# A change to a kernel

A Trainium2 kernel in raw Bass. Each change is traced through the code before it is run; then its result is given, and at the end why.

## The inputs

From the reference program:

~~~python
kernel_name = 'mk_cond_resid_d2_seqx_r2_2d6c65'
~~~

The reference program's inputs, by name, type and shape:

~~~text
x: float32 [16, 512, 512]
cond_1024: float32 [16, 512]
L0_cond_base_up: float32 [512, 512]
L0_cond_base_down: float32 [512, 512]
L0_cond_ln_gamma: float32 [512]
L0_cond_ln_beta: float32 [512]
L0_cond_W1: float32 [512, 512]
L0_cond_bias1: float32 [512]
L0_cond_W2: float32 [512, 16384]
L0_cond_bias2: float32 [16384]
L1_cond_Wx: float32 [512, 512]
L1_cond_Wh: float32 [512, 512]
L1_cond_b: float32 [512]
~~~

## The kernel

This version passes the check below. Parts that the changes do not touch are left out, as marked.

~~~python
from contextlib import ExitStack
import concourse.bass as bass
from concourse import mybir
P = 128
F32 = mybir.dt.float32
F32R = mybir.dt.float32r
BF16 = mybir.dt.bfloat16
U32 = mybir.dt.uint32
ALU = mybir.AluOpType
ACT = mybir.ActivationFunctionType
AX = mybir.AxisListType
RANK = 8
LN_EPS = 1e-5
PARTS = 3
GROUPS = 2
REPS = 2
HI, LO = 0, 1
PASSES = ((HI, HI), (HI, LO), (LO, HI))
BULK_BANKS = 6
BANK_XT = (0, 1, 3, 0)
BANK_Y = (2, 4, 1, 2)
BANK_U = 5
BANK_MID = (3, 4, 0, 1)
BANK_V = 2
BANK_OUT = (5, 3, 4, 0)
BANK_XW = (1, 2, 5, 3)
def portions(costs, slots):
    total, out, i, at = sum(costs), [], 0, 0.0
    for n in range(slots):
        first = i
        while i < len(costs) and at + costs[i] / 2 <= total * (n + 1) / slots:
            at += costs[i]
            i += 1
        out.append((first, i if n < slots - 1 else len(costs)))
    return out
def dense_items(kt, rank):
    main = [[(m, k, p) for k in range(kt) for p in range(len(PASSES))] for m in range(kt)]
    low = [[(m, g, -1 - w) for g in range(GROUPS) for w in (HI, LO)] for m in range(kt)]
    if rank:
        items = main[0] + main[1][:6] + low[0] + main[1][6:] + low[1]
    else:
        items = main[0][:9] + main[1][:9] + main[0][9:] + main[1][9:]
    for m in range(2, kt):
        items += main[m] + (low[m] if rank else [])
    return items
SLOT_XT = (0, 4)
SLOT_Y = (1, 5)
SLOT_U = (2, 6)
SLOT_MID = (6, 14)
SLOT_V = (14, 16)
SLOT_OUT = (16, 24)
SLOT_XW = (24, 32)
def build(nc: bass.Bass, x, cond, down, up, gamma, beta, w1, bias1, w2, bias2, wx, wh, b, y):
    B, T, D = x.shape
    KT = D // P
    TC = 512 // B
    NC = T // TC
    HT = KT // 2
    COLS = B * TC
    JB = P // TC
    JT = B // JB
    GB = B // GROUPS
    GC = GB * TC
    QUARTER = D * RANK
    W2C = P * RANK
    assert COLS == 512 and GB * RANK * REPS == P and NC % 2 == 0 and KT == JT == 4 and TC == 32
    with ExitStack() as ctx:
        def sb(name, shape, dt=F32):
            return ctx.enter_context(nc.sbuf_tensor(name, shape, dt))
        def psum(name, shape, dt=F32):
            return ctx.enter_context(nc.psum_tensor(name, shape, dt))
        def sem(name):
            return ctx.enter_context(nc.semaphore(name))
        down_s = sb("down_s", [P, 2, KT, D], F32R)
        up_s = sb("up_s", [P, 2, KT, D], F32R)
        wx_s = sb("wx_s", [P, 2, KT, D], F32R)
        wh_s = sb("wh_s", [P, PARTS, KT, D], BF16)
        a2_s = sb("a2_s", [P, 2, KT, GROUPS, P], F32R)
        b1_s = sb("b1_s", [P, 2, KT, GROUPS, P], F32R)
        b2_s = sb("b2_s", [P, 2, GROUPS, D], F32R)
        a1_s = sb("a1_s", [P, 2, GROUPS, D], F32R)
        RING = 5
        work = sb("work", [P, RING + 1, KT * 512])
        x1 = work[:, 0:2, :].rearrange("p s (k n) -> p s k n", k=KT)
        xw = work[:, 2:4, :].rearrange("p s (k n) -> p s k n", k=KT)
        xn = work[:, 4, :].rearrange("p (j n) -> p j n", j=JT)
        yn = work[:, 5, :].rearrange("p (j n) -> p j n", j=JT)
        stage = sb("stage", [P, 2, KT, D])
        act_s = sb("act_s", [P, 2, KT, COLS], F32R)
        mid_s = sb("mid_s", [P, 2, KT, COLS], F32R)
        gel = sb("gel", [P, 2, COLS])
        rank = sb("rank", [P, COLS])
# ... lines 93 to 110 left out
        vT = sb("vT", [P, 4, KT])
# ... lines 112 to 114 left out
        R = [rec[:, f, 0:HT * 4 * B].rearrange("p (m j b) -> p m j b", m=HT, j=4) for f in range(2)]
        bulk = psum("bulk", [P, BULK_BANKS, 512])
# ... lines 117 to 142 left out
        h0_done = sem("h0_done")
        y_tr = sem("y_tr")
        x_tr = sem("x_tr")
        u_mm = sem("u_mm")
        mid_mm = sem("mid_mm")
        v_mm = sem("v_mm")
        out_mm = sem("out_mm")
        xw_mm = sem("xw_mm")
        rec_mm = sem("rec_mm")
        y_done = sem("y_done")
        xhi_done = sem("xhi_done")
        xlo_done = sem("xlo_done")
        rank_sel = sem("rank_sel")
        rank_rnd = sem("rank_rnd")
        rank_done = sem("rank_done")
        gel_done = sem("gel_done")
        mid_done = sem("mid_done")
        x1_part = sem("x1_part")
        x1_done = sem("x1_done")
        x1hi_done = sem("x1hi_done")
        x1lo_done = sem("x1lo_done")
        xw_done = sem("xw_done")
        z_done = sem("z_done")
        tanh_done = sem("tanh_done")
        rem_done = sem("rem_done")
        h_done = sem("h_done")
        xw_placed = sem("xw_placed")
        sum_done = sem("sum_done")
        w2_v = w2.rearrange("(k p) n -> p k n", p=P)
        W2_TILES = [(q, dt) for q in (2, 3, 1, 0) for dt in range(KT)]
        def need(eng, s, n):
            if not isinstance(n, int) or n > 0:
                eng.wait_ge(s, n)
        def dma_x(eng, c, j):
            for i in range(JB):
                eng.dma_start(xn[i * TC:(i + 1) * TC, j, :],
                              x[j * JB + i, bass.ds(c * TC, TC), :]).then_inc(x_in[j], 16)
        block = ctx.enter_context(nc.Block())
        def plan(rank, slots):
            items = dense_items(KT, rank)
            parts = portions([1 if p >= 0 else 0.5 for _, _, p in items], slots[1] - slots[0])
            ends = {max(i for i, it in enumerate(items) if it[0] == m): m for m in range(KT)}
            starts = {min(i for i, it in enumerate(items) if it[0] == m): m for m in range(KT)}
            at = {m: slots[0] + next(n for n, (a, z) in enumerate(parts) if a <= i < z) for i, m in ends.items()}
            return items, parts, starts, ends, at
        MID, OUT, XW = plan(True, SLOT_MID), plan(True, SLOT_OUT), plan(False, SLOT_XW)
        MID_AT, OUT_AT, XW_AT = MID[-1], OUT[-1], XW[-1]
        def tile_at(at, t):
            return [m for m in range(KT) if at[m] == t]
        def run_chunks(eng, chunk):
            chunk(-1, 0, recur=False, y_on=False)
            chunk(0, 0, y_on=False)
            with eng.Fori(0, (NC - 2) // 2) as i:
                chunk(i * 2 + 1, 1)
                chunk(i * 2 + 2, 0)
            chunk(NC - 1, 1, bulk_on=False)
            chunk(NC, 0, recur=False, bulk_on=False)
        @block.sync
        def _(sp):
            sp.dma_start(cn[:, 0, :], cond).then_inc(cond_in, 16)
            for v, vec in enumerate((gamma, beta, bias1, b)):
                sp.dma_start(vecs[v * KT:(v + 1) * KT, :], vec.rearrange("(k p) -> k p", p=P)).then_inc(vec_in, 16)
            for q in range(4):
                sp.dma_start(bias2T[:, q], bias2[q * QUARTER:(q + 1) * QUARTER].rearrange(
                    "(k p r) -> p k r", p=P, r=RANK)).then_inc(small_in, 16)
            sp.dma_start(work[:, RING - 1, :].rearrange("p (k n) -> p k n", k=KT),
                         w1.rearrange("(k p) n -> p k n", p=P)).then_inc(w1_in, 16)
            def load_w2(n):
                q, dt = W2_TILES[n // 2]
                if n == RING - 1:
                    sp.wait_ge(hT_mm, 1)
                if n >= RING:
                    sp.wait_ge(row_mm, n - RING + 1)
                c0 = q * QUARTER + dt * W2C + n % 2 * 512
                sp.dma_start(work[:, n % RING, :].rearrange("p (k n) -> p k n", k=KT),
                             w2_v[:, :, c0:c0 + 512]).then_inc(w2_in[n % RING], 16)
            for n in range(RING - 1):
                load_w2(n)
            for n, w in enumerate((down, up)):
                sp.dma_start(stage[:, n], w.rearrange("(k p) n -> p k n", p=P)).then_inc(stage_in[n], 16)
            for n in range(RING - 1, 2 * RING):
                load_w2(n)
            for n, w in enumerate((wx, wh)):
                if n == 0:
                    sp.wait_ge(stage_used, 1)
                else:
                    sp.wait_ge(up_tr, KT)
                sp.dma_start(stage[:, n], w.rearrange("(k p) n -> p k n", p=P)).then_inc(stage_in[n], 16)
            for n in range(2 * RING, 2 * len(W2_TILES)):
                load_w2(n)
            sp.wait_ge(row_mm, 2 * len(W2_TILES) - 2)
            for j in range(JT):
                dma_x(sp, 0, j)
            def next_x(c):
                sp.wait_ge(x_tr, c * KT)
                for j in range(JT):
                    dma_x(sp, c, j)
            def store_y(c):
                for j in range(JT):
                    sp.wait_ge(y_done, c * JT + j + 1)
                    for i in range(JB):
                        sp.dma_start(y[j * JB + i, bass.ds(c * TC, TC), :],
                                     yn[i * TC:(i + 1) * TC, j, :]).then_inc(y_out[j], 16)
            next_x(1)
            next_x(2)
            with sp.Fori(0, NC - 3) as c:
                next_x(c + 3)
                store_y(c)
            for c in range(NC - 3, NC):
                store_y(c)
            for j in range(JT):
                sp.wait_ge(y_out[j], 16 * JB * NC)
        @block.gpsimd
        def _(pool):
            nc.gpsimd.memset(ident[:], 0.0).then_inc(pool_set, 1)
            nc.gpsimd.memset(mask_b[:], 1.0).then_inc(pool_set, 1)
            pool.wait_ge(pool_set, 2)
            nc.gpsimd.affine_select(out=ident[:], in_=ident[:], compare_op=ALU.not_equal, fill=1.0, base=0,
                                    pattern=[[-1, P]], channel_multiplier=1).then_inc(pool_set, 1)
            for rep in range(REPS):
                m = mask_b[:, rep, :]
                base = -rep * GB * RANK
                nc.gpsimd.affine_select(out=m, in_=m, compare_op=ALU.is_ge, fill=0.0, base=base,
                                        pattern=[[-RANK, GB]], channel_multiplier=1).then_inc(pool_set, 1)
                pool.wait_ge(pool_set, 4 + 2 * rep)
                nc.gpsimd.affine_select(out=m, in_=m, compare_op=ALU.is_ge, fill=0.0, base=RANK - 1 - base,
                                        pattern=[[RANK, GB]], channel_multiplier=-1).then_inc(pool_set, 1)
            def chunk(c, par, recur=True, bulk_on=True, y_on=True):
                if not recur:
                    return
                for t in range(TC):
                    n = c * TC + t
                    if t == 0:
                        need(pool, x1lo_done, (c + 1) * KT)
                    pool.wait_ge(tanh_done, 2 * n + 2)
                    xs = x1[:, par].rearrange("p k (b t) -> p k b t", t=TC)[:, :, :, t]
                    nc.gpsimd.tensor_tensor(xs, xs, hf[:, t % 4], ALU.add).then_inc(sum_done, 1)
            run_chunks(pool, chunk)
        @block.scalar
        def _(act):
            act.wait_ge(chain, 5)
            nc.scalar.activation(ln[:, 4:5], ln[:, 3:4], ACT.Sqrt).then_inc(sqrt_done, 1)
            act.wait_ge(hT_mm, 1)
            act.wait_ge(vT_done, 1)
            for m in range(KT):
                last = nc.scalar.activation(hT[:, m, :], bulk[:, 1, m * B:(m + 1) * B], ACT.Gelu,
                                            bias=vT[:, 2, m:m + 1])
            last.then_inc(hT_done, 1)
            for n in range(2 * len(W2_TILES)):
                act.wait_ge(row_mm, n + 1)
                if n >= 4:
                    act.wait_ge(fac_mm, n // 2 - 1)
                nc.scalar.copy(wrow[:, n // 2 % 2, n % 2 * 512:n % 2 * 512 + 512],
                               bulk[0:B, 2 + n % 2, :]).then_inc(row_done, 1)
            def place(par, t, f):
                nc.scalar.activation(R[f][:, :, 3, :],
                                     xw[:, par].rearrange("p k (b t) -> p k b t", t=TC)[:, f * HT:(f + 1) * HT, :, t],
                                     ACT.Copy).then_inc(xw_placed, 1)
            def chunk(c, par, recur=True, bulk_on=True, y_on=True):
                nxt, np_ = c + 1, 1 - par if recur else par
                for t in range(TC):
                    for f in range(2) if recur else ():
                        n = c * TC + t
                        half = slice(f * HT, (f + 1) * HT)
                        act.wait_ge(z_done, 2 * n + f + 1)
                        nc.scalar.activation(hs[:, half, 0, :], z[:, half], ACT.Tanh)
                        if f == 0 and not (isinstance(n, int) and n < 4):
                            act.wait_ge(sum_done, n - 3)
                        nc.scalar.activation(hf[:, t % 4, half], z[:, half], ACT.Tanh).then_inc(tanh_done, 1)
                        if t + 1 < TC:
                            place(par, t + 1, f)
                    if bulk_on and SLOT_XT[0] <= t < SLOT_XT[1]:
                        k = t - SLOT_XT[0]
                        act.wait_ge(x_tr, nxt * KT + k + 1)
                        if k == 0:
                            need(act, xw_mm, nxt * KT)
                        nc.scalar.copy(act_s[:, HI, k], bulk[:, BANK_XT[k], :]).then_inc(xhi_done, 1)
                    if y_on and SLOT_Y[0] <= t < SLOT_Y[1]:
                        j = t - SLOT_Y[0]
                        act.wait_ge(y_tr, (c - 1) * JT + j + 1)
                        nc.scalar.copy(yn[:, j, :], bulk[:, BANK_Y[j], :]).then_inc(y_done, 1)
                    if y_on and recur and t == TC - 1:
                        for j in range(JT):
                            act.wait_ge(y_out[j], 16 * JB * c)
                    if not bulk_on:
                        continue
                    for m in tile_at(MID_AT, t):
                        act.wait_ge(mid_mm, nxt * KT + m + 1)
                        need(act, mid_done, nxt * KT + m - 1)
                        if m == 0:
                            need(act, out_mm, nxt * KT)
                        nc.scalar.activation(gel[:, m % 2], bulk[:, BANK_MID[m], :], ACT.Gelu)
                        nc.scalar.activation(mid_s[:, HI, m], bulk[:, BANK_MID[m], :],
                                             ACT.Gelu).then_inc(gel_done, 1)
                    for m in tile_at(OUT_AT, t - 1):
                        act.wait_ge(x1_done, nxt * KT + m + 1)
                        nc.scalar.copy(act_s[:, HI, m], x1[:, np_, m]).then_inc(x1hi_done, 1)
                    for m in tile_at(XW_AT, t):
                        act.wait_ge(xw_mm, nxt * KT + m + 1)
                        nc.scalar.activation(xw[:, np_, m], bulk[:, BANK_XW[m], :], ACT.Identity,
                                             bias=vT[:, 3, m:m + 1]).then_inc(xw_done, 1)
                if bulk_on:
                    for f in range(2):
                        if recur:
                            act.wait_ge(z_done, 2 * TC * (c + 1) - 1 + f)
                        act.wait_ge(xw_done, nxt * KT + (f + 1) * HT)
                        place(np_, 0, f)
            run_chunks(act, chunk)
        @block.vector
        def _(dve):
            links = [0]
            def link(ins):
                links[0] += 1
                ins.then_inc(chain, 1)
                dve.wait_ge(chain, links[0])
            dve.wait_ge(cond_in, 16)
            link(nc.vector.tensor_reduce(ln[:, 0:1], cn[:, 0, :], AX.X, ALU.add))
            link(nc.vector.tensor_scalar(ln[:, 1:2], ln[:, 0:1], 1.0 / D, None, ALU.mult))
            link(nc.vector.tensor_scalar(cn[:, 1, :], cn[:, 0, :], ln[:, 1:2], None, ALU.subtract))
            link(nc.vector.tensor_tensor_reduce(out=gel[0:B, 0, :], in0=cn[:, 1, :], in1=cn[:, 1, :], scale=1.0,
                                                scalar=0.0, op0=ALU.mult, op1=ALU.add, accum_out=ln[:, 2:3]))
            link(nc.vector.tensor_scalar(ln[:, 3:4], ln[:, 2:3], 1.0 / D, LN_EPS, ALU.mult, ALU.add))
            dve.wait_ge(sqrt_done, 1)
            link(nc.vector.reciprocal(ln[:, 5:6], ln[:, 4:5]))
            link(nc.vector.tensor_scalar(ln[:, 6:7], ln[:, 5:6], ln[:, 5:6], ln[:, 3:4], ALU.mult, ALU.mult))
            link(nc.vector.tensor_scalar(ln[:, 7:8], ln[:, 6:7], -0.5, 1.5, ALU.mult, ALU.add))
            link(nc.vector.tensor_scalar(ln[:, 6:7], ln[:, 7:8], ln[:, 5:6], None, ALU.mult))
            link(nc.vector.tensor_scalar(cn[:, 1, :], cn[:, 1, :], ln[:, 6:7], None, ALU.mult))
            dve.wait_ge(vec_tr, 1)
            nc.vector.tensor_copy(vT[:], bulk[:, 2, 0:4 * KT].rearrange("p (v k) -> p v k", v=4)).then_inc(vT_done, 1)
            dve.wait_ge(cond_tr, 1)
            dve.wait_ge(vT_done, 1)
            dve.wait_ge(small_in, 64)
            for k in range(KT):
                last = nc.vector.tensor_scalar(cT[:, k, :], bulk[:, 0, k * B:(k + 1) * B], vT[:, 0, k:k + 1],
                                               vT[:, 1, k:k + 1], ALU.mult, ALU.add)
            last.then_inc(cT_done, 1)
            h0 = bulk[:, 0, KT * B:2 * KT * B].rearrange("p (k b) -> p k b", k=KT)
# ... lines 381 to 394 left out
            def split(dst, n):
                link(nc.vector.tensor_copy(dst[:, HI], stage[:, n]))
                nc.vector.tensor_tensor(dst[:, LO], stage[:, n], dst[:, HI].bitcast(F32),
                                        ALU.subtract).then_inc(stage_used, 1)
            def factor(n):
# ... lines 400 to 414 left out
                else:
                    dst = (a1_s if q == 0 else b2_s)[:, :, :, dt * P:(dt + 1) * P]
                    src = bulk[:, 4 + n % 2, 0:GROUPS * P].rearrange("p (g n) -> p g n", g=GROUPS)
                    dve.wait_ge(fac_tr, (n % 8) - 3 if n < 8 else (n - 12) + 5)
                link(nc.vector.tensor_copy(dst[:, HI], src))
                nc.vector.tensor_tensor(dst[:, LO], src, dst[:, HI].bitcast(F32), ALU.subtract).then_inc(fac_split, 1)
            dve.wait_ge(stage_in[0], 16)
            split(down_s, 0)
# ... lines 423 to 430 left out
            dve.wait_ge(stage_in[0], 32)
            split(wx_s, 0)
            for n in range(4, 6):
                factor(n)
# ... lines 435 to 440 left out
            link(nc.vector.tensor_tensor(wh_s[:, 2], stage[:, 1], wh_s[:, 1], ALU.subtract))
            for n in range(8, len(W2_TILES)):
                factor(n)
            def chunk(c, par, recur=True, bulk_on=True, y_on=True):
                nxt, np_ = c + 1, 1 - par if recur else par
                for t in range(TC):
                    if recur:
                        n = c * TC + t
                        for f in range(2):
                            dve.wait_ge(rec_mm, 2 * n + f + 1)
                            nc.vector.tensor_reduce(z[:, f * HT:(f + 1) * HT], R[f].rearrange("p m j b -> p m b j"),
                                                    AX.X, ALU.add).then_inc(z_done, 1)
                        for f in range(2):
                            half = slice(f * HT, (f + 1) * HT)
                            dve.wait_ge(tanh_done, 2 * n + f + 1)
                            nc.vector.tensor_tensor(hs[:, half, 1, :], hf[:, t % 4, half], hs[:, half, 0, :],
                                                    ALU.subtract)
                            nc.vector.tensor_tensor(hrem[:, half], hf[:, t % 4, half], hs[:, half, 0, :],
                                                    ALU.subtract).then_inc(rem_done, 1)
                            dve.wait_ge(rem_done, 2 * n + f + 1)
                            nc.vector.tensor_tensor(hs[:, half, 2, :], hrem[:, half], hs[:, half, 1, :],
                                                    ALU.subtract).then_inc(h_done, 1)
                    if not bulk_on:
                        continue
                    if SLOT_XT[0] <= t < SLOT_XT[1]:
                        k = t - SLOT_XT[0]
                        dve.wait_ge(xhi_done, nxt * KT + k + 1)
                        nc.vector.tensor_tensor(act_s[:, LO, k], bulk[:, BANK_XT[k], :],
                                                act_s[:, HI, k].bitcast(F32), ALU.subtract).then_inc(xlo_done, 1)
                    for e, last_slot, mm, bank in ((0, SLOT_U[1] - 1, u_mm, BANK_U), (1, SLOT_V[1] - 1, v_mm, BANK_V)):
                        if t == last_slot:
                            dve.wait_ge(mm, nxt + 1)
                            nc.vector.tensor_copy(seen[:], bulk[:, bank, 0:1])
                            nc.vector.copy_predicated(rank[:], mask[:], bulk[:, bank, :]).then_inc(rank_sel, 1)
                        if t == last_slot + 1:
                            dve.wait_ge(rank_sel, 2 * nxt + e + 1)
                            nc.vector.tensor_copy(rank_hi[:], rank[:]).then_inc(rank_rnd, 1)
                            dve.wait_ge(rank_rnd, 2 * nxt + e + 1)
                            if e == 0:
                                need(dve, out_mm, nxt * KT)
                            else:
                                dve.wait_ge(mid_mm, (nxt + 1) * KT)
                            nc.vector.scalar_tensor_tensor(out=rank_s[:], in0=rank_hi[:].bitcast(F32),
                                                           scalar=negsel[:, 0:1], in1=rank[:], op0=ALU.mult,
                                                           op1=ALU.add).then_inc(rank_done, 1)
                    for m in tile_at(MID_AT, t - 1):
                        dve.wait_ge(gel_done, nxt * KT + m + 1)
                        nc.vector.tensor_tensor(mid_s[:, LO, m], gel[:, m % 2], mid_s[:, HI, m].bitcast(F32),
                                                ALU.subtract).then_inc(mid_done, 1)
                    for m in tile_at(OUT_AT, t):
                        dve.wait_ge(out_mm, nxt * KT + m + 1)
                        if m == 0:
                            need(dve, y_tr, c * JT)
                        nc.vector.scalar_tensor_tensor(out=x1[:, np_, m], in0=act_s[:, LO, m].bitcast(F32), scalar=2.0,
                                                       in1=bulk[:, BANK_OUT[m], :], op0=ALU.mult,
                                                       op1=ALU.add).then_inc(x1_part, 1)
                        dve.wait_ge(x1_part, nxt * KT + m + 1)
                        nc.vector.scalar_tensor_tensor(out=x1[:, np_, m], in0=act_s[:, HI, m].bitcast(F32), scalar=2.0,
                                                       in1=x1[:, np_, m], op0=ALU.mult,
                                                       op1=ALU.add).then_inc(x1_done, 1)
                    for m in tile_at(OUT_AT, t - 1):
                        dve.wait_ge(x1hi_done, nxt * KT + m + 1)
                        nc.vector.tensor_tensor(act_s[:, LO, m], x1[:, np_, m], act_s[:, HI, m].bitcast(F32),
                                                ALU.subtract).then_inc(x1lo_done, 1)
            run_chunks(dve, chunk)
        @block.tensor
        def _(pe):
# ... lines 508 to 535 left out
            def turn(n):
                pe.wait_ge(fac_done, n + 1)
                if n >= 2:
                    pe.wait_ge(fac_split, n - 1)
                for g in range(GROUPS):
                    last = nc.tensor.transpose(bulk[:, 4 + n % 2, g * P:(g + 1) * P],
                                               fac[:, n % 2, g].rearrange("p e b r -> p (e b r)"), ident[:])
                last.then_inc(fac_tr, 1)
            def spread(n):
                pe.wait_ge(row_done, 2 * n + 2)
                if n >= 2:
                    pe.wait_ge(fac_done, n - 1)
                wv = wrow[:, n % 2, :].rearrange("b (d r) -> b d r", r=RANK)
                for r in range(RANK):
                    last = nc.tensor.transpose(bulk[:, n % 2, r * B:(r + 1) * B], wv[:, :, r], ident[0:B, 0:B])
                last.then_inc(fac_mm, 1)
# ... lines 552 to 566 left out
            turn(len(W2_TILES) - 1)
            pe.wait_ge(fac_split, len(W2_TILES))
            def rank_in(out_bank, fac_s, src, k):
                for g in range(GROUPS):
                    for p, (a, w) in enumerate(PASSES):
                        last = nc.tensor.matmul(bulk[:, out_bank, g * GC:(g + 1) * GC], fac_s[:, w, k, g, :],
                                                src[:, a, k, g * GC:(g + 1) * GC], start=(k == g == p == 0),
                                                stop=(k == KT - 1 and p == len(PASSES) - 1), skip_group_check=True)
                return last
            def dense(stage_plan, i, banks, w_s, src, rank_f, done):
                items, _, starts, ends, _ = stage_plan
                m, k, p = items[i]
                if p >= 0:
                    a, w = PASSES[p]
                    mm = nc.tensor.matmul(bulk[:, banks[m], :], w_s[:, w, k, m * P:(m + 1) * P], src[:, a, k, :],
                                          start=(i in starts), stop=(i in ends), skip_group_check=True)
                else:
                    mm = nc.tensor.matmul(bulk[:, banks[m], k * GC:(k + 1) * GC],
                                          rank_f[:, -1 - p, k, m * P:(m + 1) * P], rank_s[:, k * GC:(k + 1) * GC],
                                          start=False, stop=(i in ends), skip_group_check=True)
                if i in ends:
                    mm.then_inc(done, 1)
            def quadrant(fo, fi):
                for m in range(HT):
                    for k in range(fi * HT, (fi + 1) * HT):
                        for q in range(PARTS):
                            n = fo * HT + m
                            last = nc.tensor.matmul(R[fo][:, m, 0:PARTS, :], wh_s[:, q, k, n * P:(n + 1) * P],
                                                    hs[:, k, :, :], start=(m == k == q == 0),
                                                    stop=(k == KT - 1 and q == PARTS - 1), skip_group_check=True)
                return last
            def chunk(c, par, recur=True, bulk_on=True, y_on=True):
                nxt, np_ = c + 1, 1 - par if recur else par
                for t in range(TC):
                    if recur:
                        n = c * TC + t
                        need(pe, h_done, 2 * n - 1)
                        pe.wait_ge(xw_placed, 2 * n + 1)
                        quadrant(0, 0)
                        pe.wait_ge(xw_placed, 2 * n + 2)
                        quadrant(1, 0)
                        need(pe, h_done, 2 * n)
                        quadrant(0, 1).then_inc(rec_mm, 1)
                        quadrant(1, 1).then_inc(rec_mm, 1)
                    if bulk_on and SLOT_XT[0] <= t < SLOT_XT[1]:
                        k = t - SLOT_XT[0]
                        if k == 1:
                            need(pe, xw_done, nxt * KT - 3)
                        if k == 2:
                            need(pe, xw_done, nxt * KT)
                        if k == 3:
                            pe.wait_ge(xlo_done, nxt * KT + 1)
                        for j in range(JT):
                            if k == 0:
                                pe.wait_ge(x_in[j], 16 * JB * (nxt + 1))
                            last = nc.tensor.transpose(bulk[:, BANK_XT[k], j * P:(j + 1) * P],
                                                       xn[:, j, k * P:(k + 1) * P], ident[:])
                        last.then_inc(x_tr, 1)
                    if y_on and SLOT_Y[0] <= t < SLOT_Y[1]:
                        j = t - SLOT_Y[0]
                        if j == 0:
                            pe.wait_ge(sum_done, c * TC)
                            if recur:
                                pe.wait_ge(xw_done, c * KT + 2)
                        if j == 2 and bulk_on:
                            pe.wait_ge(xlo_done, nxt * KT + 2)
                        if j == 3:
                            pe.wait_ge(y_done, (c - 1) * JT + 1)
                        for k in range(KT):
                            last = nc.tensor.transpose(bulk[:, BANK_Y[j], k * P:(k + 1) * P],
                                                       x1[:, 1 - par, k, j * P:(j + 1) * P], ident[:])
                        last.then_inc(y_tr, 1)
                    if not bulk_on:
                        continue
                    if SLOT_U[0] <= t < SLOT_U[1]:
                        k = t - SLOT_U[0]
                        pe.wait_ge(xlo_done, nxt * KT + k + 1)
                        last = rank_in(BANK_U, a2_s, act_s, k)
                        if k == KT - 1:
                            last.then_inc(u_mm, 1)
                    if SLOT_MID[0] <= t < SLOT_MID[1]:
                        for i in range(*MID[1][t - SLOT_MID[0]]):
                            m, _, p = MID[0][i]
                            if i in MID[2] and m in (1, 3) and y_on:
                                pe.wait_ge(y_done, (c - 1) * JT + (2 if m == 1 else 3))
                            if p == -1 and m == 0:
                                pe.wait_ge(rank_done, 2 * nxt + 1)
                            dense(MID, i, BANK_MID, down_s, act_s, b2_s, mid_mm)
                    if SLOT_V[0] <= t < SLOT_V[1]:
                        if t == SLOT_V[0] and y_on:
                            pe.wait_ge(y_done, c * JT)
                        for k in (2 * (t - SLOT_V[0]), 2 * (t - SLOT_V[0]) + 1):
                            pe.wait_ge(mid_done, nxt * KT + k + 1)
                            last = rank_in(BANK_V, b1_s, mid_s, k)
                        if t == SLOT_V[1] - 1:
                            last.then_inc(v_mm, 1)
                    if SLOT_OUT[0] <= t < SLOT_OUT[1]:
                        for i in range(*OUT[1][t - SLOT_OUT[0]]):
                            m, _, p = OUT[0][i]
                            if i == 0:
                                pe.wait_ge(rank_sel, 2 * nxt + 1)
                            if p == -1 and m == 0:
                                pe.wait_ge(rank_done, 2 * nxt + 2)
                            dense(OUT, i, BANK_OUT, up_s, mid_s, a1_s, out_mm)
                    if SLOT_XW[0] <= t < SLOT_XW[1]:
                        for i in range(*XW[1][t - SLOT_XW[0]]):
                            m, k, p = XW[0][i]
                            if p == 0 and m == 0:
                                pe.wait_ge(x1lo_done, nxt * KT + k + 1)
                            dense(XW, i, BANK_XW, wx_s, act_s, None, xw_mm)
            run_chunks(pe, chunk)
_INS = ["x", "cond_1024", "L0_cond_base_down", "L0_cond_base_up", "L0_cond_ln_gamma", "L0_cond_ln_beta", "L0_cond_W1",
        "L0_cond_bias1", "L0_cond_W2", "L0_cond_bias2", "L1_cond_Wx", "L1_cond_Wh", "L1_cond_b"]
def kernel(**inputs):
    import numpy as _np
    import concourse.bacc as _bacc
    from concourse import mybir as _mybir
    from concourse.bass_utils import run_bass_kernel_spmd as _run
    nc = _bacc.Bacc("TRN2", target_bir_lowering=False, num_devices=1)
    arrays, args = {}, []
    for name in _INS:
        a = _np.ascontiguousarray(inputs[name])
        arrays[f"in_{name}_dram"] = a
        args.append(nc.dram_tensor(f"in_{name}_dram", a.shape, _mybir.dt.from_np(a.dtype), kind="ExternalInput").ap())
    out = nc.dram_tensor("out_0_dram", inputs["x"].shape, _mybir.dt.float32, kind="ExternalOutput").ap()
    build(nc, *args, out)
    r = _run(nc, [arrays], core_ids=[0])
    return r.results[0]["out_0_dram"]
~~~

## The check

Each version is built for the chip and then run in the instruction-level simulator with its race detector on. The run must end, and the outputs must be finite and agree with the reference within bounds. A version can fail by a data race, a semaphore race, a deadlock, NaN or inf, wrong values, a read of memory that it has not written, or a refusal by the build. The simulator fills memory that was never written with NaN and refuses most reads of bytes that still belong to an earlier tile.

## Change 1, to the kernel above

~~~diff
--- before.py
+++ after.py
@@ -17,21 +17,21 @@
 HI, LO = 0, 1
 PASSES = ((HI, HI), (HI, LO), (LO, HI))
 BULK_BANKS = 6
-BANK_XT = (0, 1, 3, 0)
-BANK_Y = (2, 4, 1, 2)
-BANK_U = 5
-BANK_MID = (3, 4, 0, 1)
-BANK_V = 2
-BANK_OUT = (5, 3, 4, 0)
-BANK_XW = (1, 2, 5, 3)
-def portions(costs, slots):
+BANK_XT = (0, 1, 3, 4)
+BANK_Y = (2, 5, 0, 1)
+BANK_U = 2
+BANK_MID = (3, 4, 5, 0)
+BANK_V = 1
+BANK_OUT = (2, 3, 4, 5)
+BANK_XW = (0, 1, 2, 3)
+def portions(costs, shares):
     total, out, i, at = sum(costs), [], 0, 0.0
-    for n in range(slots):
-        first = i
-        while i < len(costs) and at + costs[i] / 2 <= total * (n + 1) / slots:
+    for n in range(len(shares)):
+        first, end = i, total * sum(shares[:n + 1]) / sum(shares)
+        while i < len(costs) and at + costs[i] / 2 <= end:
             at += costs[i]
             i += 1
-        out.append((first, i if n < slots - 1 else len(costs)))
+        out.append((first, i if n < len(shares) - 1 else len(costs)))
     return out
 def dense_items(kt, rank):
     main = [[(m, k, p) for k in range(kt) for p in range(len(PASSES))] for m in range(kt)]
@@ -43,13 +43,15 @@
     for m in range(2, kt):
         items += main[m] + (low[m] if rank else [])
     return items
-SLOT_XT = (0, 4)
-SLOT_Y = (1, 5)
-SLOT_U = (2, 6)
-SLOT_MID = (6, 14)
-SLOT_V = (14, 16)
-SLOT_OUT = (16, 24)
-SLOT_XW = (24, 32)
+XT_SLOT = (0, 0, 1, 1)
+Y_SLOT = (0, 1, 2, 2)
+U_SLOT = (2, 3, 3, 4)
+V_SLOT = (14, 14, 15, 15)
+MID_SLOTS = (4, (0.5,) + (1,) * 9)
+OUT_SLOTS = (16, (1,) * 9)
+XW_SLOTS = (25, (1,) * 6 + (0.7,))
+XLO_AT = (0, 0, 1, 2)
+XALL_AT = (3, 5, 6, 7)
 def build(nc: bass.Bass, x, cond, down, up, gamma, beta, w1, bias1, w2, bias2, wx, wh, b, y):
     B, T, D = x.shape
     KT = D // P
@@ -157,7 +159,7 @@
         rank_done = sem("rank_done")
         gel_done = sem("gel_done")
         mid_done = sem("mid_done")
-        x1_part = sem("x1_part")
+        x_all = sem("x_all")
         x1_done = sem("x1_done")
         x1hi_done = sem("x1hi_done")
         x1lo_done = sem("x1lo_done")
@@ -178,14 +180,15 @@
                 eng.dma_start(xn[i * TC:(i + 1) * TC, j, :],
                               x[j * JB + i, bass.ds(c * TC, TC), :]).then_inc(x_in[j], 16)
         block = ctx.enter_context(nc.Block())
-        def plan(rank, slots):
+        def plan(rank, first, shares):
             items = dense_items(KT, rank)
-            parts = portions([1 if p >= 0 else 0.5 for _, _, p in items], slots[1] - slots[0])
+            parts = portions([1 if p >= 0 else 0.5 for _, _, p in items], shares)
             ends = {max(i for i, it in enumerate(items) if it[0] == m): m for m in range(KT)}
             starts = {min(i for i, it in enumerate(items) if it[0] == m): m for m in range(KT)}
-            at = {m: slots[0] + next(n for n, (a, z) in enumerate(parts) if a <= i < z) for i, m in ends.items()}
-            return items, parts, starts, ends, at
-        MID, OUT, XW = plan(True, SLOT_MID), plan(True, SLOT_OUT), plan(False, SLOT_XW)
+            at = {m: first + next(n for n, (a, z) in enumerate(parts) if a <= i < z) for i, m in ends.items()}
+            by_slot = {first + n: range(*part) for n, part in enumerate(parts)}
+            return items, by_slot, starts, ends, at
+        MID, OUT, XW = plan(True, *MID_SLOTS), plan(True, *OUT_SLOTS), plan(False, *XW_SLOTS)
         MID_AT, OUT_AT, XW_AT = MID[-1], OUT[-1], XW[-1]
         def tile_at(at, t):
             return [m for m in range(KT) if at[m] == t]
@@ -309,16 +312,14 @@
                         if f == 0 and not (isinstance(n, int) and n < 4):
                             act.wait_ge(sum_done, n - 3)
                         nc.scalar.activation(hf[:, t % 4, half], z[:, half], ACT.Tanh).then_inc(tanh_done, 1)
-                        if t + 1 < TC:
-                            place(par, t + 1, f)
-                    if bulk_on and SLOT_XT[0] <= t < SLOT_XT[1]:
-                        k = t - SLOT_XT[0]
+                    for f in range(2) if recur and t + 1 < TC else ():
+                        place(par, t + 1, f)
+                    for k in tile_at(XT_SLOT, t) if bulk_on else ():
                         act.wait_ge(x_tr, nxt * KT + k + 1)
                         if k == 0:
                             need(act, xw_mm, nxt * KT)
                         nc.scalar.copy(act_s[:, HI, k], bulk[:, BANK_XT[k], :]).then_inc(xhi_done, 1)
-                    if y_on and SLOT_Y[0] <= t < SLOT_Y[1]:
-                        j = t - SLOT_Y[0]
+                    for j in tile_at(Y_SLOT, t - 1) if y_on else ():
                         act.wait_ge(y_tr, (c - 1) * JT + j + 1)
                         nc.scalar.copy(yn[:, j, :], bulk[:, BANK_Y[j], :]).then_inc(y_done, 1)
                     if y_on and recur and t == TC - 1:
@@ -338,15 +339,26 @@
                         act.wait_ge(x1_done, nxt * KT + m + 1)
                         nc.scalar.copy(act_s[:, HI, m], x1[:, np_, m]).then_inc(x1hi_done, 1)
                     for m in tile_at(XW_AT, t):
+                        if m == KT - 1:
+                            continue
                         act.wait_ge(xw_mm, nxt * KT + m + 1)
                         nc.scalar.activation(xw[:, np_, m], bulk[:, BANK_XW[m], :], ACT.Identity,
                                              bias=vT[:, 3, m:m + 1]).then_inc(xw_done, 1)
                 if bulk_on:
-                    for f in range(2):
-                        if recur:
-                            act.wait_ge(z_done, 2 * TC * (c + 1) - 1 + f)
-                        act.wait_ge(xw_done, nxt * KT + (f + 1) * HT)
-                        place(np_, 0, f)
+                    if recur:
+                        act.wait_ge(z_done, 2 * TC * (c + 1) - 1)
+                    act.wait_ge(xw_done, nxt * KT + KT - 1)
+                    place(np_, 0, 0)
+                    if recur:
+                        act.wait_ge(z_done, 2 * TC * (c + 1))
+                    m = KT - 1
+                    nc.scalar.activation(R[1][:, 0:HT - 1, 3, :], xw[:, np_].rearrange(
+                        "p k (b t) -> p k b t", t=TC)[:, HT:m, :, 0], ACT.Copy)
+                    act.wait_ge(xw_mm, nxt * KT + KT)
+                    nc.scalar.activation(R[1][:, HT - 1, 3, :], bulk[:, BANK_XW[m], :].rearrange(
+                        "p (b t) -> p b t", t=TC)[:, :, 0], ACT.Identity, bias=vT[:, 3, m:m + 1]).then_inc(xw_placed, 1)
+                    nc.scalar.activation(xw[:, np_, m], bulk[:, BANK_XW[m], :], ACT.Identity,
+                                         bias=vT[:, 3, m:m + 1]).then_inc(xw_done, 1)
             run_chunks(act, chunk)
         @block.vector
         def _(dve):
@@ -462,12 +474,11 @@
                                                     ALU.subtract).then_inc(h_done, 1)
                     if not bulk_on:
                         continue
-                    if SLOT_XT[0] <= t < SLOT_XT[1]:
-                        k = t - SLOT_XT[0]
+                    for k in tile_at(XLO_AT, t):
                         dve.wait_ge(xhi_done, nxt * KT + k + 1)
                         nc.vector.tensor_tensor(act_s[:, LO, k], bulk[:, BANK_XT[k], :],
                                                 act_s[:, HI, k].bitcast(F32), ALU.subtract).then_inc(xlo_done, 1)
-                    for e, last_slot, mm, bank in ((0, SLOT_U[1] - 1, u_mm, BANK_U), (1, SLOT_V[1] - 1, v_mm, BANK_V)):
+                    for e, last_slot, mm, bank in ((0, U_SLOT[-1], u_mm, BANK_U), (1, V_SLOT[-1], v_mm, BANK_V)):
                         if t == last_slot:
                             dve.wait_ge(mm, nxt + 1)
                             nc.vector.tensor_copy(seen[:], bulk[:, bank, 0:1])
@@ -483,20 +494,21 @@
                             nc.vector.scalar_tensor_tensor(out=rank_s[:], in0=rank_hi[:].bitcast(F32),
                                                            scalar=negsel[:, 0:1], in1=rank[:], op0=ALU.mult,
                                                            op1=ALU.add).then_inc(rank_done, 1)
+                    for k in tile_at(XALL_AT, t):
+                        if k == 0:
+                            need(dve, y_tr, c * JT)
+                        dve.wait_ge(xlo_done, nxt * KT + k + 1)
+                        nc.vector.tensor_tensor(x1[:, np_, k], act_s[:, HI, k].bitcast(F32),
+                                                act_s[:, LO, k].bitcast(F32), ALU.add).then_inc(x_all, 1)
                     for m in tile_at(MID_AT, t - 1):
                         dve.wait_ge(gel_done, nxt * KT + m + 1)
                         nc.vector.tensor_tensor(mid_s[:, LO, m], gel[:, m % 2], mid_s[:, HI, m].bitcast(F32),
                                                 ALU.subtract).then_inc(mid_done, 1)
                     for m in tile_at(OUT_AT, t):
                         dve.wait_ge(out_mm, nxt * KT + m + 1)
-                        if m == 0:
-                            need(dve, y_tr, c * JT)
-                        nc.vector.scalar_tensor_tensor(out=x1[:, np_, m], in0=act_s[:, LO, m].bitcast(F32), scalar=2.0,
+                        dve.wait_ge(x_all, nxt * KT + m + 1)
+                        nc.vector.scalar_tensor_tensor(out=x1[:, np_, m], in0=x1[:, np_, m], scalar=2.0,
                                                        in1=bulk[:, BANK_OUT[m], :], op0=ALU.mult,
-                                                       op1=ALU.add).then_inc(x1_part, 1)
-                        dve.wait_ge(x1_part, nxt * KT + m + 1)
-                        nc.vector.scalar_tensor_tensor(out=x1[:, np_, m], in0=act_s[:, HI, m].bitcast(F32), scalar=2.0,
-                                                       in1=x1[:, np_, m], op0=ALU.mult,
                                                        op1=ALU.add).then_inc(x1_done, 1)
                     for m in tile_at(OUT_AT, t - 1):
                         dve.wait_ge(x1hi_done, nxt * KT + m + 1)
@@ -608,72 +620,65 @@
                         need(pe, h_done, 2 * n)
                         quadrant(0, 1).then_inc(rec_mm, 1)
                         quadrant(1, 1).then_inc(rec_mm, 1)
-                    if bulk_on and SLOT_XT[0] <= t < SLOT_XT[1]:
-                        k = t - SLOT_XT[0]
-                        if k == 1:
-                            need(pe, xw_done, nxt * KT - 3)
+                    for k in tile_at(XT_SLOT, t) if bulk_on else ():
+                        if k == 0:
+                            need(pe, xw_done, nxt * KT - 2)
                         if k == 2:
                             need(pe, xw_done, nxt * KT)
-                        if k == 3:
-                            pe.wait_ge(xlo_done, nxt * KT + 1)
                         for j in range(JT):
                             if k == 0:
                                 pe.wait_ge(x_in[j], 16 * JB * (nxt + 1))
                             last = nc.tensor.transpose(bulk[:, BANK_XT[k], j * P:(j + 1) * P],
                                                        xn[:, j, k * P:(k + 1) * P], ident[:])
                         last.then_inc(x_tr, 1)
-                    if y_on and SLOT_Y[0] <= t < SLOT_Y[1]:
-                        j = t - SLOT_Y[0]
+                    for j in tile_at(Y_SLOT, t) if y_on else ():
                         if j == 0:
                             pe.wait_ge(sum_done, c * TC)
                             if recur:
-                                pe.wait_ge(xw_done, c * KT + 2)
-                        if j == 2 and bulk_on:
-                            pe.wait_ge(xlo_done, nxt * KT + 2)
-                        if j == 3:
-                            pe.wait_ge(y_done, (c - 1) * JT + 1)
+                                pe.wait_ge(xw_done, c * KT + 3)
+                        if j >= 2 and bulk_on:
+                            pe.wait_ge(xlo_done, nxt * KT + j - 1)
                         for k in range(KT):
                             last = nc.tensor.transpose(bulk[:, BANK_Y[j], k * P:(k + 1) * P],
                                                        x1[:, 1 - par, k, j * P:(j + 1) * P], ident[:])
                         last.then_inc(y_tr, 1)
                     if not bulk_on:
                         continue
-                    if SLOT_U[0] <= t < SLOT_U[1]:
-                        k = t - SLOT_U[0]
+                    for k in tile_at(U_SLOT, t):
+                        if k == 0 and y_on:
+                            pe.wait_ge(y_done, (c - 1) * JT + 1)
                         pe.wait_ge(xlo_done, nxt * KT + k + 1)
                         last = rank_in(BANK_U, a2_s, act_s, k)
                         if k == KT - 1:
                             last.then_inc(u_mm, 1)
-                    if SLOT_MID[0] <= t < SLOT_MID[1]:
-                        for i in range(*MID[1][t - SLOT_MID[0]]):
-                            m, _, p = MID[0][i]
-                            if i in MID[2] and m in (1, 3) and y_on:
-                                pe.wait_ge(y_done, (c - 1) * JT + (2 if m == 1 else 3))
-                            if p == -1 and m == 0:
-                                pe.wait_ge(rank_done, 2 * nxt + 1)
-                            dense(MID, i, BANK_MID, down_s, act_s, b2_s, mid_mm)
-                    if SLOT_V[0] <= t < SLOT_V[1]:
-                        if t == SLOT_V[0] and y_on:
+                    for i in MID[1].get(t, ()):
+                        m, _, p = MID[0][i]
+                        if i in MID[2] and m in (2, 3) and y_on:
+                            pe.wait_ge(y_done, (c - 1) * JT + m)
+                        if p == -1 and m == 0:
+                            pe.wait_ge(rank_done, 2 * nxt + 1)
+                        dense(MID, i, BANK_MID, down_s, act_s, b2_s, mid_mm)
+                    for k in tile_at(V_SLOT, t):
+                        if k == 0 and y_on:
                             pe.wait_ge(y_done, c * JT)
-                        for k in (2 * (t - SLOT_V[0]), 2 * (t - SLOT_V[0]) + 1):
-                            pe.wait_ge(mid_done, nxt * KT + k + 1)
-                            last = rank_in(BANK_V, b1_s, mid_s, k)
-                        if t == SLOT_V[1] - 1:
+                        pe.wait_ge(mid_done, nxt * KT + k + 1)
+                        last = rank_in(BANK_V, b1_s, mid_s, k)
+                        if k == KT - 1:
                             last.then_inc(v_mm, 1)
-                    if SLOT_OUT[0] <= t < SLOT_OUT[1]:
-                        for i in range(*OUT[1][t - SLOT_OUT[0]]):
-                            m, _, p = OUT[0][i]
-                            if i == 0:
-                                pe.wait_ge(rank_sel, 2 * nxt + 1)
-                            if p == -1 and m == 0:
-                                pe.wait_ge(rank_done, 2 * nxt + 2)
-                            dense(OUT, i, BANK_OUT, up_s, mid_s, a1_s, out_mm)
-                    if SLOT_XW[0] <= t < SLOT_XW[1]:
-                        for i in range(*XW[1][t - SLOT_XW[0]]):
-                            m, k, p = XW[0][i]
-                            if p == 0 and m == 0:
-                                pe.wait_ge(x1lo_done, nxt * KT + k + 1)
-                            dense(XW, i, BANK_XW, wx_s, act_s, None, xw_mm)
+                    for i in OUT[1].get(t, ()):
+                        m, _, p = OUT[0][i]
+                        if i == 0:
+                            pe.wait_ge(rank_sel, 2 * nxt + 1)
+                        if p == -1 and m == 0:
+                            pe.wait_ge(rank_done, 2 * nxt + 2)
+                        dense(OUT, i, BANK_OUT, up_s, mid_s, a1_s, out_mm)
+                    for i in XW[1].get(t, ()):
+                        m, k, p = XW[0][i]
+                        if i in XW[2] and m == 1:
+                            pe.wait_ge(rank_sel, 2 * nxt + 2)
+                        if p == 0 and m == 0:
+                            pe.wait_ge(x1lo_done, nxt * KT + k + 1)
+                        dense(XW, i, BANK_XW, wx_s, act_s, None, xw_mm)
             run_chunks(pe, chunk)
 _INS = ["x", "cond_1024", "L0_cond_base_down", "L0_cond_base_up", "L0_cond_ln_gamma", "L0_cond_ln_beta", "L0_cond_W1",
         "L0_cond_bias1", "L0_cond_W2", "L0_cond_bias2", "L1_cond_Wx", "L1_cond_Wh", "L1_cond_b"]
~~~

### Trace

1. The hunks, in order.
   - Bank tuples, `portions(costs, shares)` and slot tables: XT banks 0,1,3,4; Y 2,5,0,1; U 2; MID 3,4,5,0; V 1; OUT 2,3,4,5; XW 0,1,2,3.
   - `x1_part` is replaced by `x_all`; `plan` returns `by_slot` ranges.
   - ACT: `place` moves after both tanh halves; Y copies move to slot+1; XW tile 3 leaves the loop and is handled at chunk end, with R[1] filled partly from PSUM bank 3.
   - DVE: xlo at `XLO_AT`; new x1 = HI + LO at `XALL_AT`; one `scalar_tensor_tensor` in place of two.
   - PE: new slot tests and new waits on xw_done, xlo_done, y_done and rank_sel.

2. Slots. KT = 4, TC = 32, B = 16. A rank plan costs 48 + 16·0.5 = 56.
   - MID: shares sum to 9.5, 5.89 per full slot from slot 4. Tiles end at cost 20, 28, 42, 56, so slots 7, 9, 11, 13. Low items of tile 0 start at cost 18, slot 7.
   - OUT: 6.22 per slot from 16, so ends at 19, 20, 22, 24.
   - XW: total 48, 7.16 per full slot from 25, so ends at 27, 28, 29, 31. Tile 2's last item has 35 + 0.5 <= 35.8, which puts it in slot 29. Tile 2 is thus copied in the ACT loop and only tile 3 is deferred.

3. Does every bank reuse have a wait for the previous reader?
   - Bank 0: XW0 → XT0 by `need(pe, xw_done, nxt * KT - 2)` (tiles 0 and 1); XT0 → Y2 by xlo_done nxt·4+1; Y2 → MID3 by y_done (c-1)·4+3; MID3 → XW0 through V's mid_done.
   - Bank 1: XW1 → XT1 by the same -2; XT1 → Y3 by xlo_done +2; Y3 → V by y_done c·4; V → XW1 by `rank_sel, 2 * nxt + 2`.
   - Bank 2: XW2 → Y0 by xw_done c·4+3; Y0 → U by y_done (c-1)·4+1; U → OUT0 by rank_sel 2·nxt+1; OUT0 → XW2 through x1lo_done.
   - Bank 3: XW3 → XT2 by the k == 2 wait for all four; XT2 → MID0 because U waited for all xlo_done; MID0 → OUT1 through mid_done; OUT1 → XW3 through x1lo_done.
   - Bank 4: OUT2 → XT3 through x1lo_done; XT3 → MID1 through U; MID1 → OUT2 through mid_done.
   - Bank 5: OUT3 → Y1 through x1lo_done; Y1 → MID2 by y_done +2; MID2 → OUT3 through mid_done.
   No bank is left open.

4. Edge trips for banks. At c = 0 there is no Y, and U's bank 2 follows XW2, covered by XT k == 2. At c = NC-1 `bulk_on` is off; Y's banks 2, 0, 1 held XW2, XW0, XW1, and xw_done c·4+3 covers tiles 0 to 2. At c = NC, Y waits sum_done NC·32, which follows tanh_done, issued on ACT after the earlier y copies. At c = -1 the printed `fac_split` wait covers banks 4 and 5; some setup lines are left out.

5. Is the new early write of x1[:, np_] safe? The previous contents are read by the Y transposes; `need(dve, y_tr, c * JT)` at k == 0 (t = 3) orders it, and y_tr reaches c·4 at PE t = 2. Y itself waited for sum_done, so the pool's adds are over. In chunk -1 the bytes alias work[:, 0], last read by setup matmuls; xlo_done follows x_tr, and the Trainium skill's PE page has matmuls complete in program order. That write is ordered.

6. Arithmetic and operands of the new sum: act_s HI + LO gives x, then 2·x1 + bulk, one PSUM input, all starting at partition 0. The self read of LO is behind `dve.wait_ge(xlo_done, nxt * KT + k + 1)`, and the in-place read of x1 is behind `x_all`. act_s HI is overwritten only after x1_done, later than x_all. Values agree up to rounding.

7. Can the reordered waits lock? DVE xlo for k = 0, 1 at t = 0 needs PE and ACT at t = 0; U k = 3 at t = 4 needs xlo from t = 2; rank_done at DVE t = 5 feeds MID at slot 7; mid_done 4 at DVE t = 14 feeds V at t = 15; rank_done at t = 16 feeds OUT slot 18; x1lo for k = 3 at t = 25 feeds XW slot 27. Every wait looks to an earlier point. Counts also hold: xw_done still gains 4 per chunk, xw_placed 2 per step.

8. The chunk end on ACT. `place(np_, 0, 0)` follows xw_done nxt·4+3. R[1] is written after z_done 2·TC·(c+1), its first piece from xw tile 2 and its second from bank 3 after xw_mm nxt·4+4. Shapes are [P,1,16] and [P,16]. The increment of xw_placed sits on the second piece, and only afterwards comes `nc.scalar.activation(xw[:, np_, m], bulk[:, BANK_XW[m], :], ...)` with xw_done.

9. Who next reads xw[:, np_, 3]? In the following chunk, at t = 0, `place(par, t + 1, f)` with f = 1 reads xw k = 2, 3 at column 1, on ACT itself. In the old code `act.wait_ge(xw_done, nxt * KT + (f + 1) * HT)` preceded this; that wait for the fourth tile is removed. Does another wait imply it?
   - ACT waits z_done 2n+1 and 2n+2 for n = c'·TC. These follow rec_mm, which follows xw_placed 2n+2, whose increment is on the instruction before the xw write. No cover.
   - sum_done n-3 concerns step n-4, earlier still. DVE does both reductions before any tanh_done wait, so z_done 2n+2 does not depend on a tanh issued after the write.
   - PE's Y wait is xw_done c'·4+3, tile 2 only, and XT k = 0 waits two short. The full wait is XT k == 2, at PE t = 1, too late.
   From t = 1 on, z_done depends on h_done and so on tanh_done, later ACT instructions; only the t = 0 place is exposed, in every chunk from 0 on.

10. Does ACT's queue order close it? ACT is a strict FIFO, which orders issue. The skill's VectorE page measures same-engine reads after writes as stale without a semaphore, including a ScalarE accumulator output used as the next operation's scale, and notes that one intervening DVE operation removed the effect. Here four tanh and one `place` lie between, so real data is probably right. nothing on a semaphore orders write and read, and the kernel elsewhere places self waits on such pairs (`link`, `rem_done`, `rank_rnd`, `x_all`, the old xw_done wait), which suggests that the detector demands an order.

11. The moved `place` calls inside the loop keep their order and counts; the R banks remain guarded by z_done and xw_placed. Nothing further opens.

12. Weighing: banks, counts, progress and values hold. The one open pair is the ACT write of xw tile 3 at chunk end and the ACT read at t = 0 of the next chunk, present on every schedule from chunk -1 to chunk 0. The forecast is a report from the race detector on xw; the doubt is whether it treats ACT's own order as enough.

Verdict before the run: it fails with a data race (chance of passing: 22 in 100).

### Result

The version failed with a data race.

~~~text
RaceCondition: Single-core race (core 0)
READ(work) without proper synchronization with prior op WRITE(work) which is Activation instruction #60, but this READ is only synchronized with Activation instructions through #59.
Prior Instruction I-1253 : ACT Activation out=[dt.float32@work_set+5632:[[12288, 128], [1, 512]]] in=[dt.float32@bulk_set+1536:[[3072, 128], [1, 512]], dt.float32@vT_set+15:[[16, 128], [1, 1]], 1, 0] func=ActivationFunctionType.Identity  update:S[xw_done]++1
Current Instruction I-1261 : ACT Activation out=[dt.float32@rec_set+560:[[1024, 128], [64, 2], [1, 16]]] in=[dt.float32@work_set+5121:[[12288, 128], [32, 32]], 0, 1, 0] func=ActivationFunctionType.Copy  update:S[xw_placed]++1
~~~

## Trying a fix

Step 9 found this: write I-1253 is the deferred `xw[:, np_, m]` activation, Activation #60, and read I-1261 is the f = 1 `place` at t = 0, covered through #59. This repair supplies its full `xw_done` count before that read.

~~~diff
--- before.py
+++ after.py
@@ -314,4 +314,6 @@
                         nc.scalar.activation(hf[:, t % 4, half], z[:, half], ACT.Tanh).then_inc(tanh_done, 1)
                     for f in range(2) if recur and t + 1 < TC else ():
+                        if t == 0 and f == 1:
+                            act.wait_ge(xw_done, (c + 1) * KT)
                         place(par, t + 1, f)
                     for k in tile_at(XT_SLOT, t) if bulk_on else ():
~~~

Before chunk c starts, ACT has issued exactly (c + 1)·KT increments of `xw_done`, the last on the deferred write, so the wait orders that write before the read and cannot lock. Later reads of `xw` follow it in ACT's order. Tiles 0 to 2 were already covered by the wait for KT - 1. No count changes. The remaining risk is a second race that this one hid, in the regrouped banks or the early `x1` write; the recount shows none. Chance of passing: 88 in 100.

The patched version passed the check.

The run confirms that the added wait closes the reported race and that no further one shows in the simulator; the patched version was not run on a chip. It is a cure: the t = 0, f = 1 `place` now waits for the deferred write itself. What it gives up is overlap of that one read with the write's completion, once per chunk; the deferred tile 3 and all else of the change stay. The printed lines show no other place to mend.

## Why change 1 failed

The rule comes from the message: ACT's own queue order does not count as completion, so such a read needs an explicit drain of ACT before it, or a wait that covers, directly or through other engines, the write's own increment or one on a later compute instruction of ACT's. The Trainium skill's VectorE page likewise finds same-engine reads after writes stale without a semaphore, in the consecutive operations that it measured.

Before the change, the f = 1 trip of `act.wait_ge(xw_done, nxt * KT + (f + 1) * HT)` gave that cover.

Whether a chip would read stale data is unsettled: four tanh and one `place` lie between, and the page's one intervening operation that removed the effect was measured on the Vector engine.

The trace in hindsight. The forecast was right. Steps 9 and 10 decided it and hold: step 9 found the pair that no wait covers, and step 10 took the kernel's own self waits as a sign that queue order is not enough. The result settles step 12's doubt: the detector does not accept ACT's queue order. The reported pair is the one named, of ACT's write at a chunk's end and its read at t = 0 of the next. The pass of the patched version agrees with steps 3 to 7 on banks, values and progress in the simulator. Steps 4 and 5 rested partly on left-out setup lines.

To carry over. When an engine's last write to a buffer is moved behind the semaphore increment that the following work hangs on, check that the same engine's next read of what it wrote still follows an explicit drain of that engine, or a wait that covers, directly or through other engines, that write's own increment or one on a later compute instruction of the same engine; queue order alone did not satisfy the detector here.
